# Two-layer attention and mixture-of-experts tower over 1024 tokens

A Trainium2 kernel in raw Bass, and a series of changes to it. Each change is traced through the code, then its result is given.

Each engine runs its own program inside one `nc.Block()`, and named semaphores alone order them. The first expert layer takes eight experts in turn: `sp` loads expert weights into `raw[j]`, the scalar engine copies them into `w_hi[j]`, and gpsimd stores the remainder in `w_lo[j]`. The tensor engine runs `up` into banks 0 to 3 and `down` into bank `6 + c`, with three products for each split pair of operands. The scalar engine applies Silu, the vector engine splits the hidden values and scales the result, and gpsimd adds it into `acc`. The semaphores `y_full`, `y_scaled` and `acc` are raised by 2 before the loop, so that the waits for the first expert find the count that a previous expert would have left.

## The inputs

The reference program's inputs, by name, type and shape:

~~~text
x: float32 [16, 1, 128, 128]
L0_tok_W1_w: float32 [128, 256]
L0_tok_W1_b: float32 [128]
L0_tok_W1_sw: float32 [128, 256]
L0_tok_W1_sb: float32 [128]
L0_tok_W2_w: float32 [128, 256]
L0_tok_W2_b: float32 [128]
L0_tok_W2_sw: float32 [128, 256]
L0_tok_W2_sb: float32 [128]
L0_tok_W3_w: float32 [128, 128]
L0_tok_W3_b: float32 [128]
L0_tok_eps_in1: float32 [256]
L0_tok_eps_out1: float32 [128]
L0_tok_eps_in2: float32 [256]
L0_tok_eps_out2: float32 [128]
L0_attn_qkv: float32 [128, 3, 8, 64]
L0_attn_q_bias: float32 [8, 64]
L0_attn_positional: float32 [64, 8, 64]
L0_attn_out_w: float32 [512, 128]
L0_attn_out_b: float32 [128]
L0_ffn_Wg: float32 [128, 8]
L0_ffn_bg: float32 [8]
L0_ffn_W1: float32 [8, 128, 512]
L0_ffn_b1: float32 [8, 512]
L0_ffn_W2: float32 [8, 512, 128]
L0_ffn_b2: float32 [8, 128]
L1_ffn_Wg: float32 [128, 8]
L1_ffn_W1: float32 [8, 128, 256]
L1_ffn_b1: float32 [8, 256]
L1_ffn_W2: float32 [8, 256, 128]
L1_ffn_b2: float32 [8, 128]
~~~

## The kernel

This version passes the check below. Parts that the changes do not touch are left out, as marked.

~~~python
import numpy as np
import concourse.bass as bass
from concourse import mybir
from contextlib import ExitStack
F32 = mybir.dt.float32
F32R = mybir.dt.float32r
ALU = mybir.AluOpType
ACT = mybir.ActivationFunctionType
AX = mybir.AxisListType
P = 128
B, L, X = 16, 64, 128
TOK = B * L
NT = TOK // P
HALF = TOK // 2
TH = NT // 2
KT = 2
HEADS, HD = 8, 64
NP = HEADS // 2
FREQS = 64
E0, F0 = 8, 512
FT = F0 // P
E1, F1 = 8, 256
CAP = L * 2 // E1
SLOT = 2 * CAP
EPS = 1e-5
MASKED = -1000.0 * HD ** 0.5
NREL = 4
EO, EI, EOC, BIAS = 0, 256, 260, 262
W3, B3, OB, QB, WO, BG, WG0, WG1 = 0, 128, 256, 384, 388, 900, 908, 916
SMALL = 924
IDENT, PE_, SINS, REV, SLOTS, CONSTS = 0, 128, 256, 320, 328, 360
RAW0 = F0 + FT * X + FT + 1
RAW1 = F1 + 2 * X + 2 + 1
def qkv_bank(n):
    return (0, 1, 2, 3, 5, 6)[n % 6] if n < 12 else (2, 3, 4, 5, 6, 7)[n % 6]
def tower(nc, x_cols, tok_w, tok_eps, qkv_w, pos_w, small, consts, moe0, moe1, rel_dram, comb_dram, out):
    names = ["dve_step", "in_tok_w", "in_eps", "in_x0", "in_x1", "in_small", "in_consts", "in_qkv", "in_pos", "in_moe1",
             "pads_made", "pads_out", "block_zeros", "half_made", "zeros_made",
             "eps_abs", "eps_sqrt", "eps_sign", "eps_root", "noise_outer", "noisy_w", "noisy_b", "pe_bias", "out_bias",
             "gate_full", "inner_full", "gate", "gate_cap", "gate_exp", "mish_num", "mish_den", "mish_rden",
             "mish_inner", "mish_prod", "mixed", "embed_full", "h_ready",
             "ln_stats", "ln_moments", "ln_eps", "ln_rstd", "ln_out",
             "turned", "xt_hi", "xt_lo", "qkv_w_hi", "qkv_w_lo",
             "qkv_full", "q_even", "q_odd", "k_ready", "v_ready", "emb_full", "emb_ready",
             "pos_full", "pos_ready", "rel_added", "row_max", "shifted", "scores_full", "probs", "prob_sum",
             "prob_rsum", "normed", "probs_turned", "probs_t", "heads_full", "heads_t", "mixed_full", "h1_ready",
             "gate_w_hi", "gate_w_lo", "router_full", "router", "combT_full", "combT", "comb_out",
             "w_hi", "w_lo", "p1_full", "silu", "h_hi", "h_lo", "y_full", "y_scaled", "acc",
             "acc_turned", "h2_ready",
             "self_full", "self_max", "self_shift", "self_probs", "self_sum", "self_rsum", "self_turned",
             "self_pt", "self_y", "h3_ready",
             "x4t", "choice_full", "choice", "choice_turned", "choice_t", "top", "slots_turned", "onehot", "gated",
             "gather_full", "gathered", "e1_full", "gelu", "e1_y_full", "e1_y", "c_turned", "c_ready",
             "y_turned", "y_ready", "h4_full", "h4_ready", "out_done"]
    with ExitStack() as ctx:
        S = {n: ctx.enter_context(nc.semaphore(n)) for n in names}
        for n in range(NREL):
            for kind in ("rel_out", "rel_in"):
                S[kind, n] = ctx.enter_context(nc.semaphore(f"{kind}{n}"))
        for n in range(2):
            for kind in ("in_raw", "in_comb"):
                S[kind, n] = ctx.enter_context(nc.semaphore(f"{kind}{n}"))
        def sb(where, name, *shape, dt=F32):
            return where.enter_context(nc.sbuf_tensor(name, [P, *shape], dt))
        bank = [ctx.enter_context(nc.psum_tensor(f"bank{n}", [P, 512], F32)) for n in range(8)]
        cst = sb(ctx, "cst", CONSTS)
        sml = sb(ctx, "sml", SMALL)
        eps = sb(ctx, "eps", BIAS + 4)
        eps_f = sb(ctx, "eps_f", 3, EOC + 2)
        pe_b3 = sb(ctx, "pe_b3", X)
        h_a = sb(ctx, "h_a", NT, X)
        h_b = sb(ctx, "h_b", NT, X)
        xn = sb(ctx, "xn", NT, X)
        xt_hi = sb(ctx, "xt_hi", TOK, dt=F32R)
        xt_lo = sb(ctx, "xt_lo", TOK, dt=F32R)
        stats = sb(ctx, "stats", 4, NT, 6)
        mv = sb(ctx, "mv", 4, NT, 2)
        var_eps = sb(ctx, "var_eps", 4, NT)
        rstd = sb(ctx, "rstd", 4, NT)
        mhalf = sb(ctx, "mhalf", NT)
        raw = [sb(ctx, f"raw{j}", RAW0) for j in range(2)]
        w_hi = [sb(ctx, f"w_hi{j}", 2 * F0, dt=F32R) for j in range(2)]
        w_lo = [sb(ctx, f"w_lo{j}", 2 * F0, dt=F32R) for j in range(2)]
        wg_hi = sb(ctx, "wg_hi", E0, dt=F32R)
        wg_lo = sb(ctx, "wg_lo", E0, dt=F32R)
        m1 = sb(ctx, "m1", E1, RAW1)
        ident = cst[:, IDENT:IDENT + P]
        with ExitStack() as tok:
            x_in = sb(tok, "x_in", 2, KT, HALF)
            tw = sb(tok, "tw", 4, KT, P)
            outer = sb(tok, "outer", 2, KT, P)
            wn = sb(tok, "wn", 2, KT, P)
            bn = sb(tok, "bn", 2)
            gate = sb(tok, "gate", 2, HALF)
# ... lines 95 to 115 left out
        with ExitStack() as mix:
            hid_hi = sb(mix, "hid_hi", 2, FT, HALF, dt=F32R)
            hid_lo = sb(mix, "hid_lo", 2, FT, HALF, dt=F32R)
            hid = sb(mix, "hid", FT, HALF)
            comb_bc = [sb(mix, f"comb_bc{j}", TOK) for j in range(2)]
            scaled = sb(mix, "scaled", 2, HALF)
            acc = sb(mix, "acc", 2, HALF)
            rt = sb(mix, "rt", 12, NT * E0)
            comb_t = sb(mix, "comb_t", P)
        with ExitStack() as sec:
            s_shift = sb(sec, "s_shift", NT, L)
            s_prob = sb(sec, "s_prob", NT, P)
            s_pt = sb(sec, "s_pt", NT, P)
            s_row = sb(sec, "s_row", 3, NT)
            x4t = sb(sec, "x4t", NT, P)
            choice = sb(sec, "choice", 4, NT, E1)
            crow = sb(sec, "crow", 3, NT)
            st = sb(sec, "st", 6, P)
            top8 = sb(sec, "top8", 4, 8)
            onehot = sb(sec, "onehot", NT, E1, SLOT)
            gated = sb(sec, "gated", NT, E1, SLOT)
            x_g = sb(sec, "x_g", E1, NT, SLOT)
            hmid = sb(sec, "hmid", 2, 2, NT * SLOT)
            y_g = sb(sec, "y_g", NT, E1, SLOT)
            y_nat = sb(sec, "y_nat", NT, 2, X)
            c_mat = sb(sec, "c_mat", NT, 2, P)
        block = ctx.enter_context(nc.Block())
        def read_rel(sp, t):
            n, k = t % NREL, t // NREL
            sp.wait_ge(S["rel_out", n], 16 * (k + 1))
            if k:
                sp.wait_ge(S["rel_added"], t - NREL + 1)
            for n2 in range(2):
                sp.dma_start(rel_sb[n2 * L:(n2 + 1) * L, n].rearrange("p b c n -> p b (c n)"),
                             bass.AP(tensor=rel_dram.tensor, offset=n * P * 1024 + n2 * L * 1024 + (L - 1) * NP,
                                     ap=[[1024 - NP, L], [512, 2], [1, 256]])).then_inc(S["rel_in", n], 16)
        @block.sync
        def _(sp):
            sp.dma_start(eps[:], tok_eps).then_inc(S["in_eps"], 16)
            sp.dma_start(tw[:], tok_w).then_inc(S["in_tok_w"], 16)
            sp.dma_start(x_in[:, 0], x_cols[:, 0]).then_inc(S["in_x0"], 16)
            sp.dma_start(x_in[:, 1], x_cols[:, 1]).then_inc(S["in_x1"], 16)
            sp.dma_start(cst[:], consts).then_inc(S["in_consts"], 16)
            sp.dma_start(sml[:], small).then_inc(S["in_small"], 16)
            sp.dma_start(pw[0:FREQS], pos_w).then_inc(S["in_pos"], 16)
            for e in range(2):
                sp.dma_start(raw[e][:], moe0[e]).then_inc(S["in_raw", e], 16)
            sp.wait_ge(S["pads_made"], 1)
            for n in range(NREL):
                sp.dma_start(bass.AP(tensor=rel_dram.tensor, offset=n * P * 1024 + 256, ap=[[1024, P], [512, 2], [1, 256]]),
                             pads[:]).then_inc(S["pads_out"], 16)
            sp.dma_start(m1[:], moe1).then_inc(S["in_moe1"], 16)
            sp.wait_ge(S["pads_out"], 16 * NREL)
            for t in range(NT):
# ... lines 170 to 172 left out
                if k:
                    sp.wait_ge(S["rel_in", n], 32 * k)
                sp.dma_start(bass.AP(tensor=rel_dram.tensor, offset=base, ap=[[1024, P], [512, 2], [1, 256]]),
                             pos_sb[:, n].rearrange("p b c n -> p b (c n)")).then_inc(S["rel_out", n], 16)
                if t >= 1:
                    read_rel(sp, t - 1)
            read_rel(sp, NT - 1)
            sp.wait_ge(S["combT"], 1)
            sp.dma_start(comb_dram, comb_t[0:NT * E0]).then_inc(S["comb_out"], 16)
            sp.wait_ge(S["comb_out"], 16)
            for e in range(E0):
                if e >= 2:
                    sp.wait_ge(S["y_scaled"], 2 + 2 * (e - 1))
                    sp.dma_start(raw[e % 2][:], moe0[e]).then_inc(S["in_raw", e % 2], 16)
                sp.dma_start(comb_bc[e % 2][:], bass.AP(tensor=comb_dram.tensor, offset=e * TOK, ap=[[0, P], [1, TOK]]))\
                    .then_inc(S["in_comb", e % 2], 16)
            out_v = out.rearrange("(t b) l x -> (b l) t x", b=2)
            for c in range(2):
                sp.wait_ge(S["h4_ready"], TH * (c + 1))
                sp.dma_start(out_v[:, c * TH:(c + 1) * TH], h_a[:, c * TH:(c + 1) * TH]).then_inc(S["out_done"], 16)
            sp.wait_ge(S["out_done"], 32)
        @block.gpsimd
        def _(pool):
            pool.memset(mhalf[:], -0.5).then_inc(S["half_made"], 1)
            def rstd_of(k, c):
                cols = slice(c * TH, (c + 1) * TH)
                n = 2 * k + c
                pool.wait_ge(S["ln_moments"], TH * (n + 1))
                pool.tensor_scalar(var_eps[:, k, cols], mv[:, k, cols, 1], EPS, None, ALU.add).then_inc(S["ln_eps"], 1)
                pool.wait_ge(S["ln_eps"], n + 1)
                pool.tensor_tensor(rstd[:, k, cols], var_eps[:, k, cols], mhalf[:, cols], ALU.pow).then_inc(S["ln_rstd"], 1)
            pool.wait_ge(S["in_consts"], 16)
            pool.wait_ge(S["in_small"], 16)
            pool.tensor_tensor(pe_b3[:], cst[:, PE_:PE_ + X], sml[:, B3:B3 + X], ALU.add).then_inc(S["pe_bias"], 1)
            for c in range(2):
                pool.wait_ge(S["mish_inner"], c + 1)
                pool.wait_ge(S["mish_num"], c + 1)
                pool.tensor_tensor(inner[:, c], inner[:, c], num[:, c], ALU.mult).then_inc(S["mish_prod"], 1)
            pool.wait_ge(S["half_made"], 1)
            for c in range(2):
                rstd_of(0, c)
            for t in range(NT):
                pool.tensor_tensor(h_b[:, t], h_a[:, t], sml[:, OB:OB + X], ALU.add).then_inc(S["out_bias"], 1)
            for t in range(NT):
                a = score[:, t % 4].rearrange("p n b j -> p (n b) j")
                pool.wait_ge(S["prob_rsum"], t + 1)
                pool.tensor_tensor(a, a, srow[:, 2, t].unsqueeze(2).broadcast_to([P, 8, L]), ALU.mult)\
                    .then_inc(S["normed"], 1)
            pool.wait_ge(S["w_hi"], 1)
            pool.tensor_tensor(w_lo[0][:], raw[0][:, 0:2 * F0], w_hi[0][:].bitcast(F32), ALU.subtract).then_inc(S["w_lo"], 1)
            for c in range(2):
                rstd_of(1, c)
            pool.memset(acc[:], 0.0).then_inc(S["acc"], 2)
            def low_weights(e, j):
                pool.wait_ge(S["w_hi"], e + 1)
                pool.tensor_tensor(w_lo[j][:], raw[j][:, 0:2 * F0], w_hi[j][:].bitcast(F32), ALU.subtract)\
                    .then_inc(S["w_lo"], 1)
            def accumulate(e, c):
                pool.wait_ge(S["y_scaled"], 2 + 2 * e + c + 1)
                pool.wait_ge(S["acc"], 2 + 2 * e + c)
                pool.tensor_tensor(acc[:, c], acc[:, c], scaled[:, c], ALU.add).then_inc(S["acc"], 1)
            with pool.Fori(0, 3) as i:
                for j in range(2):
                    low_weights(2 * i + (j + 1), 1 - j)
                    for c in range(2):
                        accumulate(2 * i + j, c)
            low_weights(7, 1)
            for e in (6, 7):
                for c in range(2):
                    accumulate(e, c)
            pool.memset(s_prob[:], 0.0).then_inc(S["zeros_made"], 1)
            for k in (2, 3):
                for c in range(2):
                    rstd_of(k, c)
        @block.scalar
        def _(act):
            act.dma_start(qw[:], qkv_w).then_inc(S["in_qkv"], 16)
            act.wait_ge(S["in_eps"], 16)
            act.activation(eps_f[:, 0], eps[:, 0:BIAS], ACT.Abs).then_inc(S["eps_abs"], 1)
# ... lines 252 to 257 left out
            def turned_hi(n, b, cols):
                act.wait_ge(S["turned"], n + 1)
                act.activation(xt_hi[:, cols], bank[b][:], ACT.Copy).then_inc(S["xt_hi"], 1)
            def copy_qkv(c):
                for np_ in range(NP):
                    n = 12 * c + np_
                    act.wait_ge(S["qkv_full"], n + 1)
                    act.activation(q_block[0:L, np_, c * 8:(c + 1) * 8, 0, :],
                                   bank[qkv_bank(n)][0:L].rearrange("p (b i) -> p b i", b=8), ACT.Identity,
                                   bias=sml[0:L, QB + np_:QB + np_ + 1]).then_inc(S["q_even"], 1)
                for np_ in range(NP):
                    n = 12 * c + NP + np_
                    act.wait_ge(S["qkv_full"], n + 1)
                    act.activation(kt_sb[:, np_, c * HALF:(c + 1) * HALF], bank[qkv_bank(n)][:], ACT.Copy)\
                        .then_inc(S["k_ready"], 1)
            def copy_pos(t):
                act.wait_ge(S["pos_full"], t + 1)
                if t >= NREL:
                    act.wait_ge(S["rel_out", t % NREL], 16 * (t // NREL))
                act.activation(pos_sb[:, t % NREL].rearrange("p b c n -> p n b c"),
                               bank[t % 2][:].rearrange("p (n b c) -> p n b c", n=NP, b=2), ACT.Copy)\
                    .then_inc(S["pos_ready"], 1)
            turned_hi(0, 7, slice(0, HALF))
            copy_qkv(0)
            turned_hi(1, 4, slice(HALF, TOK))
            for t in range(2):
                copy_pos(t)
            copy_qkv(1)
            for t in range(2, NREL):
                copy_pos(t)
            act.wait_ge(S["in_raw", 0], 16)
            act.activation(w_hi[0][:], raw[0][:, 0:2 * F0], ACT.Copy).then_inc(S["w_hi"], 1)
            act.wait_ge(S["in_small"], 16)
            act.activation(wg_hi[:], sml[:, WG0:WG0 + E0], ACT.Copy).then_inc(S["gate_w_hi"], 1)
            for t in range(NT + 1):
                if t >= 1:
                    act.wait_ge(S["probs_turned"], t)
                    if t >= 3:
                        act.wait_ge(S["heads_full"], t - 2)
                    act.activation(probs_t[:, (t - 1) % 2].rearrange("p n j -> p (n j)"), bank[4][:], ACT.Copy)\
                        .then_inc(S["probs_t"], 1)
                if t < NT:
                    act.wait_ge(S["shifted"], t + 1)
                    a = score[:, t % 4].rearrange("p n b j -> p (n b j)")
# ... lines 302 to 304 left out
                if t >= 1:
                    act.wait_ge(S["heads_full"], t)
                    if t >= 3:
                        act.wait_ge(S["mixed_full"], t - 2)
                    for b2 in range(2):
                        act.activation(heads_t[:, (t - 1) % 2, :, b2 * L:(b2 + 1) * L],
                                       bank[5 + b2][:, 0:NP * L].rearrange("p (n i) -> p n i", n=NP), ACT.Copy)\
                            .then_inc(S["heads_t"], 1)
            for c in range(2):
                turned_hi(2 + c, 6 + c, slice(c * HALF, (c + 1) * HALF))
            act.wait_ge(S["router"], 1)
            act.activation(rt[:, 9, 0:NT], rt[:, 8, 0:NT], ACT.Exp).then_inc(S["router"], 1)
            act.wait_ge(S["combT_full"], 1)
            act.activation(comb_t[0:NT * E0], bank[5][0:NT * E0, 0:P], ACT.Copy).then_inc(S["combT"], 1)
            def silus(e, c, j, first=False):
                for ft in range(FT):
                    n = 8 * e + 4 * c + ft
                    act.wait_ge(S["p1_full"], n + 1)
                    if not first:
                        act.wait_ge(S["h_lo"], n - 3)
                    b1 = 2 * F0 + ft
                    act.activation(hid[:, ft], bank[ft][:], ACT.Silu, bias=raw[j][:, b1:b1 + 1]).then_inc(S["silu"], 1)
            def high_weights(e, j):
                act.wait_ge(S["in_raw", j], 8 * (e - j) + 16)
                act.wait_ge(S["y_full"], 2 * e)
                act.activation(w_hi[j][:], raw[j][:, 0:2 * F0], ACT.Copy).then_inc(S["w_hi"], 1)
            silus(0, 0, 0, first=True)
            with act.Fori(0, 3) as i:
                for j in range(2):
                    high_weights(2 * i + (j + 1), 1 - j)
                    silus(2 * i + j, 1, j)
                    silus(2 * i + (j + 1), 0, 1 - j)
            high_weights(7, 1)
            silus(6, 1, 0)
            silus(7, 0, 1)
            silus(7, 1, 1)
            act.wait_ge(S["zeros_made"], 1)
            act.wait_ge(S["self_shift"], 1)
# ... lines 343 to 345 left out
            act.wait_ge(S["self_turned"], 1)
            act.activation(s_pt[:, 0:TH].rearrange("p t j -> p (t j)"), bank[1][:], ACT.Copy).then_inc(S["self_pt"], 1)
            act.wait_ge(S["turned"], 7)
            act.activation(x4t[:, 0:TH].rearrange("p t j -> p (t j)"), bank[0][:], ACT.Copy).then_inc(S["x4t"], 1)
            act.wait_ge(S["choice"], 1)
            act.activation(choice[:, 1], choice[:, 0], ACT.Exp).then_inc(S["choice"], 1)
            act.wait_ge(S["choice_turned"], 1)
            act.activation(st[0:NT * E1, 0], bank[3][0:NT * E1, 0:P], ACT.Copy).then_inc(S["choice_t"], 1)
            for t in range(0, NT, 2):
                act.wait_ge(S["gather_full"], t // 2 + 1)
                act.activation(x_g[:, :, t:t + 2].rearrange("p e t s -> p t e s"),
                               bank[4 + t // 2][:].rearrange("p (t e s) -> p t e s", t=2, e=E1), ACT.Copy)\
                    .then_inc(S["gathered"], 1)
            for e in range(E1):
                for ft in range(2):
                    act.wait_ge(S["e1_full"], 2 * e + ft + 1)
                    if e >= 2:
                        act.wait_ge(S["e1_y_full"], e - 1)
                    act.activation(hmid[:, e % 2, ft], bank[2 * (e % 2) + ft][:, 0:NT * SLOT], ACT.Gelu,
                                   bias=m1[:, e, RAW1 - 3 + ft:RAW1 - 2 + ft]).then_inc(S["gelu"], 1)
            for g in range(4):
                act.wait_ge(S["y_turned"], g + 1)
                act.activation(y_nat[:, 2 * g:2 * g + 2].rearrange("p t g x -> p (t g x)"), bank[g][:], ACT.Copy)\
                    .then_inc(S["y_ready"], 1)
        @block.tensor
        def _(pe):
            mm = pe.matmul
            def three(out_, l_hi, l_lo, r_hi, r_lo, start=True, stop=True):
                mm(out_, l_hi, r_hi, start=start, stop=False)
                mm(out_, l_hi, r_lo, start=False, stop=False)
                return mm(out_, l_lo, r_hi, start=False, stop=stop)
            def turn(k, c, b, src):
                for t in range(TH):
                    pe.wait_ge(S["ln_out"], (2 * k + c) * TH + t + 1)
                    last = pe.transpose(bank[b][:, t * P:(t + 1) * P], src[:, c * TH + t], ident)
                last.then_inc(S["turned"], 1)
# ... lines 382 to 433 left out
            def wait_item(n):
                c, m = n // 12, n % 12
                if m < 4:
                    pe.wait_ge(S["q_even"], 4 * c + m + 1)
                    pe.wait_ge(S["q_odd"], 4 * c + m + 1)
                elif m < 8:
                    pe.wait_ge(S["k_ready"], 4 * c + m - 3)
                else:
                    pe.wait_ge(S["v_ready"], 4 * c + m - 7)
# ... lines 443 to 531 left out
            def up(e, c, j, first=False):
                cols = slice(c * HALF, (c + 1) * HALF)
                if c == 0:
                    pe.wait_ge(S["w_lo"], e + 1)
                for ft in range(FT):
                    n = 8 * e + 4 * c + ft
                    if not first:
                        pe.wait_ge(S["silu"], n - 3)
                    w = slice(ft * P, (ft + 1) * P)
                    three(bank[ft][:], w_hi[j][:, w], w_lo[j][:, w], xt_hi[:, cols], xt_lo[:, cols])\
                        .then_inc(S["p1_full"], 1)
            def down(e, c, j):
                pe.wait_ge(S["h_lo"], 8 * e + 4 * c + 4)
                pe.wait_ge(S["y_scaled"], 2 * e + c + 1)
                for ft in range(FT):
                    w = slice(F0 + ft * X, F0 + (ft + 1) * X)
                    last = three(bank[6 + c][:], w_hi[j][:, w], w_lo[j][:, w], hid_hi[:, c, ft], hid_lo[:, c, ft],
                                 start=ft == 0, stop=ft == FT - 1)
                last.then_inc(S["y_full"], 1)
            pe.nop().then_inc(S["y_full"], 2)
            up(0, 0, 0, first=True)
            pe.wait_ge(S["router"], 3)
            pe.transpose(bank[5][0:NT * E0, 0:P], rt[:, 11], ident).then_inc(S["combT_full"], 1)
            with pe.Fori(0, 3) as i:
                for j in range(2):
                    e = 2 * i + j
                    up(e, 1, j)
                    down(e, 0, j)
                    up(2 * i + (j + 1), 0, 1 - j)
                    down(e, 1, j)
            up(6, 1, 0)
            down(6, 0, 0)
# ... lines 564 to 568 left out
            for c in range(2):
                pe.wait_ge(S["acc"], 2 + 2 * E0 - 1 + c)
                for t in range(TH):
                    last = pe.transpose(bank[4 + c][:, t * P:(t + 1) * P], acc[:, c, t * P:(t + 1) * P], ident)
                last.then_inc(S["acc_turned"], 1)
            x4f = x4t[:].rearrange("p t j -> p (t j)")
            for c in range(2):
                pe.wait_ge(S["y_scaled"], 2 + 2 * E0)
                turn(2, c, 6 + c, xn)
            for t in range(NT):
# ... lines 579 to 597 left out
            for t in range(NT):
                pe.wait_ge(S["x4t"], 2)
                last = mm(bank[2][:, t * E1:(t + 1) * E1], x4t[:, t], sml[:, WG1:WG1 + E1], start=True, stop=True)
            last.then_inc(S["choice_full"], 1)
            pe.wait_ge(S["choice"], 3)
            pe.transpose(bank[3][0:NT * E1, 0:P], choice[:, 2].rearrange("p t e -> p (t e)"), ident)\
                .then_inc(S["choice_turned"], 1)
            pe.wait_ge(S["top"], 1)
            pe.transpose(bank[2][:, 0:NT * E1], st[0:NT * E1, 5], ident[0:NT * E1, 0:NT * E1]).then_inc(S["slots_turned"], 1)
            for t in range(NT):
                pe.wait_ge(S["onehot"], 1 + t // TH)
# ... lines 609 to 614 left out
            def up1(e):
                for ft in range(2):
                    if e >= 2:
                        pe.wait_ge(S["gelu"], 2 * e - 3 + ft)
                    mm(bank[2 * (e % 2) + ft][:, 0:NT * SLOT], m1[:, e, ft * P:(ft + 1) * P],
                       x_g[:, e].rearrange("p t s -> p (t s)"), start=True, stop=True).then_inc(S["e1_full"], 1)
            def down1(e):
                pe.wait_ge(S["gelu"], 2 * e + 2)
                if e >= 2:
                    pe.wait_ge(S["e1_y"], e - 1)
                for ft in range(2):
                    last = mm(bank[4 + e % 2][:, 0:NT * SLOT], m1[:, e, F1 + ft * X:F1 + (ft + 1) * X],
                              hmid[:, e % 2, ft], start=ft == 0, stop=ft == 1)
                last.then_inc(S["e1_y_full"], 1)
            up1(0)
            for e in range(E1):
# ... lines 631 to 633 left out
                if e in (1, 3, 5, 7):
# ... lines 635 to 643 left out
                    last.then_inc(S["c_turned"], 1)
            pe.wait_ge(S["e1_y"], E1)
            for g in range(4):
                for k in range(4):
# ... lines 648 to 660 left out
        def _(dve):
            steps = [0]
            def link(ins):
                steps[0] += 1
                ins.then_inc(S["dve_step"], 1)
                dve.wait_ge(S["dve_step"], steps[0])
# ... lines 667 to 691 left out
            dve.wait_ge(S["qkv_w_hi"], 1)
            dve.tensor_tensor(qw_lo[:], qw[:], qw_hi[:].bitcast(F32), ALU.subtract).then_inc(S["qkv_w_lo"], 1)
            dve.wait_ge(S["noisy_b"], 2)
            for c in range(2):
# ... lines 696 to 712 left out
            def norm_stats(k, src, t):
                dve.bn_stats(stats[:, k, t], src[:, t]).then_inc(S["ln_stats"], 1)
            def norm_moments(k, c):
                for t in range(TH):
                    dve.wait_ge(S["ln_stats"], (2 * k + c) * TH + t + 1)
                    dve.bn_aggr(mv[:, k, c * TH + t], stats[:, k, c * TH + t]).then_inc(S["ln_moments"], 1)
            def norm_apply(k, c, src):
                dve.wait_ge(S["ln_rstd"], 2 * k + c + 1)
                for t in range(c * TH, (c + 1) * TH):
                    dve.tensor_scalar(xn[:, t], src[:, t], mv[:, k, t, 0:1], rstd[:, k, t:t + 1], ALU.subtract, ALU.mult)\
                        .then_inc(S["ln_out"], 1)
            def turned_lo(n, b, cols):
                dve.wait_ge(S["xt_hi"], n + 1)
                dve.tensor_tensor(xt_lo[:, cols], bank[b][:], xt_hi[:, cols].bitcast(F32), ALU.subtract)\
                    .then_inc(S["xt_lo"], 1)
# ... lines 728 to 740 left out
            def copy_qkv(c):
                for np_ in range(NP):
                    n = 12 * c + np_
                    dve.wait_ge(S["qkv_full"], n + 1)
                    dve.tensor_scalar(q_block[L:P, np_, c * 8:(c + 1) * 8, 1, :],
                                      bank[qkv_bank(n)][L:P].rearrange("p (b i) -> p b i", b=8),
                                      sml[L:P, QB + np_:QB + np_ + 1], None, ALU.add).then_inc(S["q_odd"], 1)
                for t in range(TH):
                    n = 12 * c + 2 * NP + t
                    dve.wait_ge(S["qkv_full"], n + 1)
                    dve.tensor_copy(v_sb[:, c * TH + t], bank[qkv_bank(n)][:]).then_inc(S["v_ready"], 1)
# ... lines 752 to 755 left out
            dve.wait_ge(S["gate_w_hi"], 1)
            dve.tensor_tensor(wg_lo[:], sml[:, WG0:WG0 + E0], wg_hi[:].bitcast(F32), ALU.subtract).then_inc(S["gate_w_lo"], 1)
            dve.wait_ge(S["out_bias"], NT)
            for t in range(NT + 2):
                if t < NT:
# ... lines 761 to 770 left out
                    dve.wait_ge(S["row_max"], t + 1)
                    dve.tensor_tensor(a, a, srow[:, 0, t].unsqueeze(2).broadcast_to([P, 8, L]), ALU.subtract)\
                        .then_inc(S["shifted"], 1)
                if t >= 2:
# ... lines 775 to 791 left out
            def bc(v):
                return v.unsqueeze(2).broadcast_to([P, NT, E0])
# ... lines 794 to 797 left out
            for k, (src, one, top) in enumerate(((0, 2, 6), (3, 4, 7))):
# ... lines 799 to 802 left out
                link(dve.tensor_tensor(lg[one], bc(row[5]), rev, ALU.is_equal))
                if k == 0:
                    link(dve.scalar_tensor_tensor(out=rt[:, 3], in0=rt[:, 2], scalar=-3.0e38, in1=rt[:, 0],
                                                          op0=ALU.mult, op1=ALU.add))
            dve.tensor_tensor(row[8], row[7], row[6], ALU.subtract).then_inc(S["router"], 1)
            dve.wait_ge(S["router"], 2)
            link(dve.tensor_scalar(row[5], row[9], 1.0, None, ALU.add))
            link(dve.reciprocal(row[6], row[5]))
            link(dve.tensor_tensor(row[7], row[9], row[6], ALU.mult))
            link(dve.tensor_tensor(lg[0], lg[2], bc(row[6]), ALU.mult))
            link(dve.tensor_tensor(lg[1], lg[4], bc(row[7]), ALU.mult))
            dve.tensor_tensor(rt[:, 11], rt[:, 0], rt[:, 1], ALU.add).then_inc(S["router"], 1)
            dve.nop().then_inc(S["y_scaled"], 2)
            def splits(e, c):
                dve.wait_ge(S["y_full"], 2 * e + c + 1)
                for ft in range(FT + 1):
                    n = 8 * e + 4 * c + ft
                    if ft < FT:
                        dve.wait_ge(S["silu"], n + 1)
                        dve.tensor_copy(hid_hi[:, c, ft], hid[:, ft]).then_inc(S["h_hi"], 1)
                    if ft:
                        dve.wait_ge(S["h_hi"], n)
                        dve.tensor_tensor(hid_lo[:, c, ft - 1], hid[:, ft - 1], hid_hi[:, c, ft - 1].bitcast(F32),
                                          ALU.subtract).then_inc(S["h_lo"], 1)
            def scale(e, c, j):
                dve.wait_ge(S["y_full"], 2 + 2 * e + c + 1)
                if c == 0:
                    dve.wait_ge(S["in_comb", j], 8 * (e - j) + 16)
                dve.wait_ge(S["acc"], 2 * e + c + 1)
                dve.scalar_tensor_tensor(out=scaled[:, c], in0=bank[6 + c][:], scalar=raw[j][:, RAW0 - 1:RAW0],
                                         in1=comb_bc[j][:, c * HALF:(c + 1) * HALF], op0=ALU.add, op1=ALU.mult)\
                    .then_inc(S["y_scaled"], 1)
            splits(0, 0)
            with dve.Fori(0, 3) as i:
                for j in range(2):
                    e = 2 * i + j
                    splits(e, 1)
                    scale(e, 0, j)
                    splits(2 * i + (j + 1), 0)
                    scale(e, 1, j)
            splits(6, 1)
            scale(6, 0, 0)
# ... lines 845 to 866 left out
            link(dve.reduce_max(s_row[:, 0], sc, AX.X))
            dve.tensor_tensor(s_shift[:], sc, s_row[:, 0].unsqueeze(2).broadcast_to([P, NT, L]), ALU.subtract)\
                .then_inc(S["self_shift"], 1)
            dve.wait_ge(S["self_probs"], 2)
# ... lines 871 to 891 left out
            link(dve.reduce_max(crow[:, 0], cl, AX.X))
            dve.tensor_tensor(choice[:, 0], cl, bc(crow[:, 0]), ALU.subtract).then_inc(S["choice"], 1)
            dve.wait_ge(S["choice"], 2)
            link(dve.reduce_sum(crow[:, 1], choice[:, 1], AX.X))
            link(dve.reciprocal(crow[:, 2], crow[:, 1]))
            dve.tensor_tensor(choice[:, 2], choice[:, 1], bc(crow[:, 2]), ALU.mult).then_inc(S["choice"], 1)
            R = slice(0, NT * E1)
# ... lines 899 to 926 left out
            for e in range(E1):
                dve.wait_ge(S["e1_y_full"], e + 1)
                dve.tensor_scalar(y_g[:, :, e], bank[4 + e % 2][:, 0:NT * SLOT].rearrange("p (t s) -> p t s", t=NT),
                                  m1[:, e, RAW1 - 1:RAW1], None, ALU.add).then_inc(S["e1_y"], 1)
                if e in (1, 3, 5, 7):
# ... lines 932 to 939 left out
def shape_tables():
    c = np.zeros((P, CONSTS), np.float32)
    c[:, IDENT:IDENT + P] = np.eye(P, dtype=np.float32)
    at = np.arange(L, dtype=np.float32)[:, None]
    div = np.exp(np.arange(0, X, 2, dtype=np.float32) * np.float32(-np.log(10000.0) / X)).astype(np.float32)
    angle = (at * div).astype(np.float32)
    enc = np.stack([np.sin(angle), np.cos(angle)], axis=-1).reshape(L, X)
    c[:, PE_:PE_ + X] = np.concatenate([enc, enc])
    index = np.arange(FREQS)
    frequency = np.pi * (2 / 2500) ** (index // 2 / (FREQS // 2 - 1))
    sins = np.sin(frequency * np.arange(L)[:, None] + np.pi / 2 * (index % 2))
    c[0:FREQS, SINS:SINS + L] = sins.astype(np.float32)[::-1].T
    c[:, REV:REV + E0] = E0 - np.arange(E0)
    c[:, SLOTS:SLOTS + SLOT] = 1 + np.arange(SLOT)
    return c
def kernel(**inputs):
# ... lines 956 to 958 left out
    def rows(v):
        return np.broadcast_to(v[None, :], (P, v.shape[0]))
    def parts(w):
        return w.reshape(-1, P, w.shape[-1]).transpose(1, 0, 2).reshape(P, -1)
    x = a["x"].reshape(B, L // 8, 16, 8, 16).transpose(2, 4, 0, 1, 3)
    x = x.reshape(KT, P, 2, HALF).transpose(1, 2, 0, 3)
    tok = {k[7:]: v for k, v in a.items() if k.startswith("L0_tok_")}
    tok_w = np.stack([parts(tok[k].T) for k in ("W1_w", "W1_sw", "W2_w", "W2_sw")], 1).reshape(P, 4, KT, P)
    tok_eps = np.concatenate(
        [rows(tok["eps_out1"]), rows(tok["eps_out2"]), tok["eps_in1"].reshape(KT, P).T, tok["eps_in2"].reshape(KT, P).T]
        + [tok[k][:, None] for k in ("eps_out1", "eps_out2", "W1_b", "W1_sb", "W2_b", "W2_sb")], 1)
    small = np.concatenate(
        [tok["W3_w"].T, rows(tok["W3_b"]), rows(a["L0_attn_out_b"]), a["L0_attn_q_bias"].reshape(NP, P).T,
         parts(a["L0_attn_out_w"]), rows(a["L0_ffn_bg"]), a["L0_ffn_Wg"], a["L1_ffn_Wg"]], 1)
    moe = []
    for layer in ("L0_ffn_", "L1_ffn_"):
        w1, b1, w2, b2 = (a[layer + k] for k in ("W1", "b1", "W2", "b2"))
        moe.append(np.stack([np.concatenate([w1[e], parts(w2[e]), b1[e].reshape(-1, P).T, b2[e][:, None]], 1)
                             for e in range(w1.shape[0])]))
    arrays = {
        "x_cols": x, "tok_w": tok_w, "tok_eps": tok_eps, "qkv_w": a["L0_attn_qkv"].reshape(X, -1),
        "pos_w": a["L0_attn_positional"].reshape(FREQS, -1), "small": small, "consts": shape_tables(),
        "moe0": moe[0], "moe1": moe[1].transpose(1, 0, 2),
    }
    nc = bacc.Bacc("TRN2", target_bir_lowering=False, num_devices=1)
    args = []
    for name, v in arrays.items():
        arrays[name] = np.ascontiguousarray(v)
        args.append(nc.dram_tensor(name, v.shape, F32, kind="ExternalInput").ap())
    args.append(nc.dram_tensor("rel_dram", (NREL, P, 1024), F32, kind="Internal").ap())
    args.append(nc.dram_tensor("comb_dram", (NT * E0, P), F32, kind="Internal").ap())
    out = nc.dram_tensor("out", (B, L, X), F32, kind="ExternalOutput").ap()
    tower(nc, *args, out)
    r = run_bass_kernel_spmd(nc, [arrays], core_ids=[0])
    return r.results[0]["out"]
~~~

## The check

Each version is built for the chip and then run in the instruction-level simulator with its race detector on. The run must end, and the outputs must be finite and agree with the reference within bounds. A version can fail by a data race (a PSUM bank conflict among them), a semaphore race, a deadlock, NaN or inf, wrong values, a read of memory that it has not written, or a refusal by the build. The simulator fills memory that was never written with NaN and refuses most reads of bytes that still belong to an earlier tile.

## Change 1, to the kernel above

~~~diff
--- before.py
+++ after.py
@@ -548,7 +548,8 @@
                     last = three(bank[6 + c][:], w_hi[j][:, w], w_lo[j][:, w], hid_hi[:, c, ft], hid_lo[:, c, ft],
                                  start=ft == 0, stop=ft == FT - 1)
                 last.then_inc(S["y_full"], 1)
-            pe.nop().then_inc(S["y_full"], 2)
+            for _ in range(2):
+                pe.nop().then_inc(S["y_full"], 1)
             up(0, 0, 0, first=True)
             pe.wait_ge(S["router"], 3)
             pe.transpose(bank[5][0:NT * E0, 0:P], rt[:, 11], ident).then_inc(S["combT_full"], 1)
@@ -812,7 +813,8 @@
             link(dve.tensor_tensor(lg[0], lg[2], bc(row[6]), ALU.mult))
             link(dve.tensor_tensor(lg[1], lg[4], bc(row[7]), ALU.mult))
             dve.tensor_tensor(rt[:, 11], rt[:, 0], rt[:, 1], ALU.add).then_inc(S["router"], 1)
-            dve.nop().then_inc(S["y_scaled"], 2)
+            for _ in range(2):
+                dve.nop().then_inc(S["y_scaled"], 1)
             def splits(e, c):
                 dve.wait_ge(S["y_full"], 2 * e + c + 1)
                 for ft in range(FT + 1):
~~~

The change replaces the tensor engine's nop adding 2 to `y_full`, and the vector engine's nop adding 2 to `y_scaled`, with two nops adding 1 each. Two things are to be checked: whether every wait on `y_full` in `splits`, `scale` and `high_weights` still stands for the `down` it is meant to follow, and whether every wait on `y_scaled` still stands for the `scale` it is meant to follow.

Each `down` adds 1 to `y_full` after the nops' 2, so `down(e, c)` brings it to 2e + c + 3. `scale(e, c)` waits for `2 + 2 * e + c + 1`, its own `down`. `splits(e, c)` waits for `2 * e + c + 1`: for e ≥ 1 that is `down(e - 1, c)`, last reader of `hid_hi[:, c]`. `high_weights` waits for `2 * e`: from e = 2 that is `down(e - 2, 1)`. Only the waits at 1 and 2 fall to nops, and none of them needs a `down` to have run. One sequencer runs both nops in turn, so 1 is always the first. `down(0, 0)` needs `h_lo`, hence `silu`, hence `p1_full` from `up(0, 0, 0, first=True)`, which stands behind both.

`scale(e, c)` likewise brings `y_scaled` to 2e + c + 3. `accumulate` waits for exactly that. `down(e, c)` waits for `2 * e + c + 1`, for e ≥ 1 the `scale(e - 1, c)` that read `bank[6 + c]`; at e = 0 the nops meet it. `sp` waits for `2 + 2 * (e - 1)`, which is `scale(e - 2, 1)`. The vector engine's nops also share one stream, ahead of every `scale`, so every count keeps its meaning.

Verdict: it passes the check.

Result: the version passed the check.

## Change 2, to the kernel above

~~~diff
--- before.py
+++ after.py
@@ -29,11 +29,12 @@
 W3, B3, OB, QB, WO, BG, WG0, WG1 = 0, 128, 256, 384, 388, 900, 908, 916
 SMALL = 924
 IDENT, PE_, SINS, REV, SLOTS, CONSTS = 0, 128, 256, 320, 328, 360
-RAW0 = F0 + FT * X + FT + 1
+RAW0 = F0 + FT * X
+NB0 = FT + 1
 RAW1 = F1 + 2 * X + 2 + 1
 def qkv_bank(n):
     return (0, 1, 2, 3, 5, 6)[n % 6] if n < 12 else (2, 3, 4, 5, 6, 7)[n % 6]
-def tower(nc, x_cols, tok_w, tok_eps, qkv_w, pos_w, small, consts, moe0, moe1, rel_dram, comb_dram, out):
+def tower(nc, x_cols, tok_w, tok_eps, qkv_w, pos_w, small, consts, moe0, moe0_b, moe1, rel_dram, comb_dram, out):
     names = ["dve_step", "in_tok_w", "in_eps", "in_x0", "in_x1", "in_small", "in_consts", "in_qkv", "in_pos", "in_moe1",
              "pads_made", "pads_out", "block_zeros", "half_made", "zeros_made",
              "eps_abs", "eps_sqrt", "eps_sign", "eps_root", "noise_outer", "noisy_w", "noisy_b", "pe_bias", "out_bias",
@@ -58,7 +59,7 @@
             for kind in ("rel_out", "rel_in"):
                 S[kind, n] = ctx.enter_context(nc.semaphore(f"{kind}{n}"))
         for n in range(2):
-            for kind in ("in_raw", "in_comb"):
+            for kind in ("in_raw", "in_bias", "in_comb"):
                 S[kind, n] = ctx.enter_context(nc.semaphore(f"{kind}{n}"))
         def sb(where, name, *shape, dt=F32):
             return where.enter_context(nc.sbuf_tensor(name, [P, *shape], dt))
@@ -79,6 +80,7 @@
         rstd = sb(ctx, "rstd", 4, NT)
         mhalf = sb(ctx, "mhalf", NT)
         raw = [sb(ctx, f"raw{j}", RAW0) for j in range(2)]
+        bias0 = [sb(ctx, f"bias0_{j}", NB0) for j in range(2)]
         w_hi = [sb(ctx, f"w_hi{j}", 2 * F0, dt=F32R) for j in range(2)]
         w_lo = [sb(ctx, f"w_lo{j}", 2 * F0, dt=F32R) for j in range(2)]
         wg_hi = sb(ctx, "wg_hi", E0, dt=F32R)
@@ -182,8 +184,10 @@
             sp.wait_ge(S["comb_out"], 16)
             for e in range(E0):
                 if e >= 2:
+                    sp.wait_ge(S["w_lo"], e - 1)
+                    sp.dma_start(raw[e % 2][:], moe0[e]).then_inc(S["in_raw", e % 2], 16)
                     sp.wait_ge(S["y_scaled"], 2 + 2 * (e - 1))
-                    sp.dma_start(raw[e % 2][:], moe0[e]).then_inc(S["in_raw", e % 2], 16)
+                sp.dma_start(bias0[e % 2][:], moe0_b[e]).then_inc(S["in_bias", e % 2], 16)
                 sp.dma_start(comb_bc[e % 2][:], bass.AP(tensor=comb_dram.tensor, offset=e * TOK, ap=[[0, P], [1, TOK]]))\
                     .then_inc(S["in_comb", e % 2], 16)
             out_v = out.rearrange("(t b) l x -> (b l) t x", b=2)
@@ -219,13 +223,13 @@
                 pool.tensor_tensor(a, a, srow[:, 2, t].unsqueeze(2).broadcast_to([P, 8, L]), ALU.mult)\
                     .then_inc(S["normed"], 1)
             pool.wait_ge(S["w_hi"], 1)
-            pool.tensor_tensor(w_lo[0][:], raw[0][:, 0:2 * F0], w_hi[0][:].bitcast(F32), ALU.subtract).then_inc(S["w_lo"], 1)
+            pool.tensor_tensor(w_lo[0][:], raw[0][:], w_hi[0][:].bitcast(F32), ALU.subtract).then_inc(S["w_lo"], 1)
             for c in range(2):
                 rstd_of(1, c)
             pool.memset(acc[:], 0.0).then_inc(S["acc"], 2)
             def low_weights(e, j):
                 pool.wait_ge(S["w_hi"], e + 1)
-                pool.tensor_tensor(w_lo[j][:], raw[j][:, 0:2 * F0], w_hi[j][:].bitcast(F32), ALU.subtract)\
+                pool.tensor_tensor(w_lo[j][:], raw[j][:], w_hi[j][:].bitcast(F32), ALU.subtract)\
                     .then_inc(S["w_lo"], 1)
             def accumulate(e, c):
                 pool.wait_ge(S["y_scaled"], 2 + 2 * e + c + 1)
@@ -286,7 +290,7 @@
             for t in range(2, NREL):
                 copy_pos(t)
             act.wait_ge(S["in_raw", 0], 16)
-            act.activation(w_hi[0][:], raw[0][:, 0:2 * F0], ACT.Copy).then_inc(S["w_hi"], 1)
+            act.activation(w_hi[0][:], raw[0][:], ACT.Copy).then_inc(S["w_hi"], 1)
             act.wait_ge(S["in_small"], 16)
             act.activation(wg_hi[:], sml[:, WG0:WG0 + E0], ACT.Copy).then_inc(S["gate_w_hi"], 1)
             for t in range(NT + 1):
@@ -317,17 +321,18 @@
             act.wait_ge(S["combT_full"], 1)
             act.activation(comb_t[0:NT * E0], bank[5][0:NT * E0, 0:P], ACT.Copy).then_inc(S["combT"], 1)
             def silus(e, c, j, first=False):
+                if c == 0:
+                    act.wait_ge(S["in_bias", j], 8 * (e - j) + 16)
                 for ft in range(FT):
                     n = 8 * e + 4 * c + ft
                     act.wait_ge(S["p1_full"], n + 1)
                     if not first:
                         act.wait_ge(S["h_lo"], n - 3)
-                    b1 = 2 * F0 + ft
-                    act.activation(hid[:, ft], bank[ft][:], ACT.Silu, bias=raw[j][:, b1:b1 + 1]).then_inc(S["silu"], 1)
+                    act.activation(hid[:, ft], bank[ft][:], ACT.Silu, bias=bias0[j][:, ft:ft + 1]).then_inc(S["silu"], 1)
             def high_weights(e, j):
                 act.wait_ge(S["in_raw", j], 8 * (e - j) + 16)
                 act.wait_ge(S["y_full"], 2 * e)
-                act.activation(w_hi[j][:], raw[j][:, 0:2 * F0], ACT.Copy).then_inc(S["w_hi"], 1)
+                act.activation(w_hi[j][:], raw[j][:], ACT.Copy).then_inc(S["w_hi"], 1)
             silus(0, 0, 0, first=True)
             with act.Fori(0, 3) as i:
                 for j in range(2):
@@ -829,7 +834,7 @@
                 if c == 0:
                     dve.wait_ge(S["in_comb", j], 8 * (e - j) + 16)
                 dve.wait_ge(S["acc"], 2 * e + c + 1)
-                dve.scalar_tensor_tensor(out=scaled[:, c], in0=bank[6 + c][:], scalar=raw[j][:, RAW0 - 1:RAW0],
+                dve.scalar_tensor_tensor(out=scaled[:, c], in0=bank[6 + c][:], scalar=bias0[j][:, FT:FT + 1],
                                          in1=comb_bc[j][:, c * HALF:(c + 1) * HALF], op0=ALU.add, op1=ALU.mult)\
                     .then_inc(S["y_scaled"], 1)
             splits(0, 0)
@@ -978,7 +983,7 @@
     arrays = {
         "x_cols": x, "tok_w": tok_w, "tok_eps": tok_eps, "qkv_w": a["L0_attn_qkv"].reshape(X, -1),
         "pos_w": a["L0_attn_positional"].reshape(FREQS, -1), "small": small, "consts": shape_tables(),
-        "moe0": moe[0], "moe1": moe[1].transpose(1, 0, 2),
+        "moe0": moe[0][:, :, :RAW0], "moe0_b": moe[0][:, :, RAW0:], "moe1": moe[1].transpose(1, 0, 2),
     }
     nc = bacc.Bacc("TRN2", target_bir_lowering=False, num_devices=1)
     args = []
~~~

The change moves the first layer's expert biases from `raw` into `bias0` with semaphore `in_bias`, and refills `raw` after a wait on `w_lo` instead of `y_scaled`. Two things are to be checked: whether `w_lo` at `e - 1` implies that every read of the previous expert's `raw` has ended, and whether each `bias0` load lands before `silus` and `scale` read it and after the previous expert's reads.

`RAW0` is now 512 + 4 × 128 = 1024, exactly the weights. Only two instructions read `raw[j]` for an expert: the scalar copy that adds to `w_hi`, and the gpsimd subtraction that adds to `w_lo`. The subtraction for expert e - 2 waits for `w_hi` at e - 1 and brings `w_lo` to e - 1. `sp` waits for that count before it loads expert e, so both reads have ended.

`moe0_b` carries the remaining five columns: `bias0[j][:, ft:ft + 1]` is b1 and column `FT` = 4 is b2. Expert e's load brings `in_bias` to 16 × (e // 2 + 1), which is `8 * (e - j) + 16`, the wait in `silus` at `c == 0`. `scale` follows `y_full`, hence `h_lo`, hence those Silus. The refill waits for `y_scaled` at 2e, set by `scale(e - 2, 1)`, after every read by the previous owner. For expert 0 the load follows `combT`, which the scalar engine raises before `silus(0, 0, 0, first=True)`, so nothing waits in a circle.

Verdict: it passes the check.

Result: the version passed the check.

## Change 3, on top of change 1

~~~diff
--- before.py
+++ after.py
@@ -222,7 +222,8 @@
             pool.tensor_tensor(w_lo[0][:], raw[0][:, 0:2 * F0], w_hi[0][:].bitcast(F32), ALU.subtract).then_inc(S["w_lo"], 1)
             for c in range(2):
                 rstd_of(1, c)
-            pool.memset(acc[:], 0.0).then_inc(S["acc"], 2)
+            pool.memset(acc[:], 0.0).then_inc(S["acc"], 1)
+            pool.nop().then_inc(S["acc"], 1)
             def low_weights(e, j):
                 pool.wait_ge(S["w_hi"], e + 1)
                 pool.tensor_tensor(w_lo[j][:], raw[j][:, 0:2 * F0], w_hi[j][:].bitcast(F32), ALU.subtract)\
~~~

The change makes the gpsimd memset of `acc` add 1 to semaphore `acc` instead of 2, and adds a nop that adds the other 1. Two things are to be checked: whether the first wait of `accumulate`, on `acc` at 2, cannot pass before the memset has completed, and whether the waits of `scale` on `acc` at 1 and 2 need no particular one of the two increments.

`acc` is raised by the memset, by the nop behind it, and once by each `accumulate`. The first `accumulate` waits for `acc` at 2. Only the memset and the nop can come before it, with 1 each, so it needs both, and the memset gives its 1 on completion. That place holds, and `scale(0, 1)`, which also waits for 2, needs both as well.

`scale(e, c)` waits for `2 * e + c + 1`, so `scale(0, 0)` waits for 1. The memset runs on the gpsimd cores; the nop runs on the sequencer. The Trainium skill's PSUM page states that a sequencer waits only for earlier instructions to be dispatched, so a trailing nop can increment while one is in flight. No line waits between the two. Either the finished memset or the nop alone can therefore make the count 1, and the wait may pass after either: a semaphore race. A chip would not be harmed, since `scale(0, 0)` reads `bank[6]`, `raw[0]` and `comb_bc[0]`, writes `scaled[:, 0]`, and never touches `acc`.

Verdict: it fails with a semaphore race.

Result: the version failed with a semaphore race.

~~~text
SemaphoreRace: DVE (I-2263) waits for semaphore $185 acc >= 1, which can be met by Pool (I-199) (incremented it to 1) and also by Pool (I-200) (incremented it to 2): on hardware the wait may pass after either.
~~~
